# A change to a kernel

A Trainium2 kernel in raw Bass. Each change is traced through the code before it is run; then its result is given, and at the end why.

## The inputs

From the reference program:

~~~python
kernel_name = 'mk_xattn_ffn_d2_seqx_r4_04dcb5'
~~~

The reference program's inputs, by name, type and shape:

~~~text
x: float32 [1, 2048, 256]
ctx_768: float32 [1, 1601, 192]
L0_xattn_Wq: float32 [256, 512]
L0_xattn_Wk: float32 [192, 512]
L0_xattn_Wv: float32 [192, 512]
L0_xattn_Wo: float32 [512, 256]
L0_xattn_bo: float32 [256]
L0_ffn_W_exp: float32 [256, 1024]
L0_ffn_b_exp: float32 [1024]
L0_ffn_up_weights: float32 [10, 512, 2, 2]
L0_ffn_up_bias: float32 [1024]
L0_ffn_down_weights: float32 [10, 512, 2, 2]
L0_ffn_W_con: float32 [1024, 256]
L0_ffn_b_con: float32 [256]
L0_ffn_down_bias: float32 [256]
L1_xattn_Wq: float32 [256, 512]
L1_xattn_Wk: float32 [192, 512]
L1_xattn_Wv: float32 [192, 512]
L1_xattn_Wout: float32 [512, 256]
L1_xattn_bout: float32 [256]
L1_ffn_wqkv: float32 [2, 256, 1536]
L1_ffn_q_scale: float32 [2, 64]
L1_ffn_k_scale: float32 [2, 64]
L1_ffn_wo: float32 [2, 512, 256]
L1_ffn_ln_g: float32 [2, 256]
L1_ffn_ln_b: float32 [2, 256]
L1_ffn_w1: float32 [2, 256, 1364]
L1_ffn_b1: float32 [2, 1364]
L1_ffn_w2: float32 [2, 682, 256]
L1_ffn_b2: float32 [2, 256]
~~~

## The kernel

This version passes the check below. Parts that the changes do not touch are left out, as marked.

~~~python
import numpy as np
import concourse.bass as bass
from concourse import mybir
from contextlib import ExitStack
F32 = mybir.dt.float32
F32R = mybir.dt.float32r
BF16 = mybir.dt.bfloat16
ALU = mybir.AluOpType
ACT = mybir.ActivationFunctionType
AX = mybir.AxisListType
P = 128
NQ = 2048
D = 256
DT = D // P
NC_ = 1601
DC = 192
HEADS, DH = 8, 64
INNER = HEADS * DH
PAIRS = HEADS // 2
CH = 512
NCH = NQ // CH
KT = -(-NC_ // P)
# ... lines 23 to 25 left out
HT0 = HID0 // P
STAGES = 10
WITHIN = 7
# ... lines 29 to 32 left out
NEG = -1e30
# ... lines 34 to 37 left out
class Scope:
# ... lines 39 to 47 left out
    def sb(self, name, shape, dt=F32):
        return self.stack.enter_context(self.nc.sbuf_tensor(f"{self.tag}_{name}", shape, dt))
    def over(self, name, at, shape, dt):
        return self.nc.alloc_sbuf_tensor_at(f"{self.tag}_{name}", shape, dt, offset=at)
    def ps(self, name, shape, dt=F32):
        return self.stack.enter_context(self.nc.psum_tensor(f"{self.tag}_{name}", shape, dt))
    def sem(self, name):
        self.sems.append(self.nc.alloc_semaphore(f"{self.tag}_{name}"))
        return self.sems[-1]
    def block(self):
        return self.stack.enter_context(self.nc.Block())
class Norm:
    def __init__(self, s, src, dst, ones_mean, eps, banks, source_ready=None):
        self.src, self.dst, self.ones_mean, self.eps, self.banks = src, dst, ones_mean, eps, banks
# ... lines 62 to 65 left out
        self.mean_ps = s.ps("mean", [P, banks, CH])
# ... lines 67 to 86 left out
    def variance(self, pe, c):
        pe.wait_ge(self.squared, c + 1)
        if c >= self.banks:
            pe.wait_ge(self.std_done, c - self.banks + 1)
        for k in range(DT):
            last = pe.matmul(self.var_ps[:, c % self.banks, :], self.ones_mean[:, :], self.sq[:, c % 2, k, :],
                             start=k == 0, stop=k == DT - 1)
        last.then_inc(self.var_done, 1)
    def centre(self, dve, c):
        dve.wait_ge(self.mean_done, c + 1)
        b = c % self.banks
        dve.tensor_tensor(self.dst[:, :, self.chunk(c)], self.src[:, :, self.chunk(c)],
                          self.mean_ps[:, b:b + 1, :].broadcast_to([P, DT, CH]), ALU.subtract).then_inc(self.centred, 1)
    def square(self, act, c):
        act.wait_ge(self.centred, c + 1)
        if c >= 2:
            act.wait_ge(self.var_done, c - 1)
        act.activation(self.sq[:, c % 2, :, :], self.dst[:, :, self.chunk(c)], ACT.Square).then_inc(self.squared, 1)
    def root(self, act, c):
        act.wait_ge(self.var_done, c + 1)
        if c >= 2:
            act.wait_ge(self.rstd_done, c - 1)
        act.activation(self.std[:, c % 2, :], self.var_ps[:, c % self.banks, :], ACT.Sqrt,
                       bias=self.eps[:, 0:1]).then_inc(self.std_done, 1)
    def invert(self, dve, c):
        dve.wait_ge(self.std_done, c + 1)
        if c >= 2:
            dve.wait_ge(self.normed, c - 1)
        dve.reciprocal(self.rstd[:, c % 2, :], self.std[:, c % 2, :]).then_inc(self.rstd_done, 1)
    def scale_all(self, pool):
        for c in range(NCH):
            pool.wait_ge(self.rstd_done, c + 1)
            pool.wait_ge(self.squared, c + 1)
# ... lines 120 to 151 stand in the diff
        for h in range(2):
            eng.dma_start(dst[h * DH:(h + 1) * DH, 1, :], src[P:DC, :]).then_inc(done, 16)
    eng.dma_start(w[:, :, 1, :], wq.rearrange("(k p) n -> p k n", p=P)).then_inc(done, 16)
    eng.wait_ge(done, 16 * 7)
def load_phase(nc, x, ctx, ident, ones_mean, ones64, eps, resid, ctx_t, hn, *weights):
    xv = x.rearrange("b (t p) d -> p (b t) d", p=P)
    TX = NQ // P
    with Scope(nc, "load") as s:
# ... lines 160 to 169 left out
        groups = []
# ... lines 171 to 176 left out
        norm = Norm(s, resid, hn, ones_mean, eps, 2, (taken, lambda c: DT * (c + 1)))
# ... lines 178 to 180 left out
        block = s.block()
        @block.sync
        def _(sp):
            for i in range(4):
                sp.dma_start(xin[:, 4 * i:4 * i + 4, :], xv[:, 4 * i:4 * i + 4, :]).then_inc(x_in[i], 16)
            load_attention_weights(sp, w_in, *weights)
# ... lines 187 to 215 left out
        def _(act):
            for at, dims in ((slice(0, DC), slice(0, DC)), (slice(DC, 2 * P), slice(P, DC))):
                act.dma_start(cin[:, 0:KT - 1, at], ctx[0, 0:(KT - 1) * P, dims].rearrange("(t p) d -> p t d", p=P)).then_inc(c_in, 16)
                act.dma_start(cin[0:LASTK, KT - 1, at], ctx[0, (KT - 1) * P:NC_, dims]).then_inc(c_in, 16)
            for c in range(NCH):
                norm.square(act, c)
                norm.root(act, c)
        @block.vector
        def _(dve):
            for n, (src, k, rows, tiles) in enumerate(groups):
# ... lines 226 to 228 left out
                dve.tensor_copy(dst[0:rows, k, t0:t0 + toks],
                                tp[0:rows, n % 4, :, :].rearrange("p j q -> p (j q)")[:, 0:toks]).then_inc(taken, 1)
# ... lines 231 to 238 left out
CHUNKS = PAIRS * NCH
STEPS = CHUNKS * KT
VPAIRS = -(-KT // 2)
RINGS = 3
QBUFS = 3
PBUFS = 6
AHEAD = 3
MIDWAY = .5
KD_STEPS = (2, 2, 2, 1)
VALUES_AFTER = {1: 2, 4: 3, 6: 2, 8: 2, 10: 2, 12: 2}
SUMS_AFTER = 4
# ... lines 250 to 255 stand in the diff
    maxima = lambda g: [("max", g, qt, j) for j in range(4) for qt in range(4)]
    def group(g):
        p, u = divmod(g - 1, NCH)
        keys = units(p + 1, u) if p + 1 < PAIRS else []
# ... lines 260 to 274 left out
    first = units(0, 4)
# ... lines 276 to 301 left out
    for n in range(STEPS + 2):
# ... lines 303 to 308 left out
        if t in VALUES_AFTER and (g or t > 1):
# ... lines 310 to 312 left out
            if valued > STEPS - KT + LAST_ADDED:
                done = max(valued - VALUES_AFTER[t], STEPS - KT + LAST_ADDED)
# ... lines 315 to 317 left out
            fill(n + 1)
        if g and g < CHUNKS:
            if t == SUMS_AFTER:
                out.append(("sums", g - 1, 0, 0))
            if t == DIVIDE_AT:
# ... lines 323 to 329 stand in the diff
        k_hi = [s.sb(f"k_hi{b}", [P, KEYW], F32R) for b in range(2)]
        kd_hi = [s.sb(f"kd_hi{b}", [P, KEYW], F32R) for b in range(2)]
# ... lines 332 to 345 left out
        st = s.ps("st", [P, 2, 2, CH])
        av = s.ps("av", [P, CH])
        ring = s.ps("ring", [P, RINGS, CH])
        consts_set = s.sem("consts_set")
        v_made, v_copied = s.sem("v_made"), s.sem("v_copied")
        ring_full, ring_read, sums_copied = s.sem("ring_full"), s.sem("ring_read"), s.sem("sums_copied")
        cast, k_copied, kd_made, kd_halved, kd_done = s.sem("cast"), s.sem("k_copied"), s.sem("kd_made"), s.sem("kd_halved"), s.sem("kd_done")
        topped, turned, shift_in = s.sem("topped"), s.sem("turned"), s.sem("shift_in")
        scored, exped, weighed, summed = s.sem("scored"), s.sem("exped"), s.sem("weighed"), s.sem("summed")
# ... lines 355 to 360 stand in the diff
        order = attention_order()
        units = {op[1:]: n for n, op in enumerate(op for op in order if op[0] == "project")}
        k_units = {op[1:]: n for n, op in enumerate(op for op in order if op[0] == "half")}
        slots, slot_reads, reads, kd_steps = {}, [], 0, 0
        reads_at, kd_at = {}, {}
        for op in order:
# ... lines 367 to 382 left out
            if op[0] in ("max", "turn"):
                slots[op] = len(slot_reads)
                for _ in range(2 if op[0] == "max" else 1):
                    reads += 1
                    slot_reads.append((ring_read, reads))
# ... lines 388 to 390 left out
        def k_block(u):
# ... lines 392 to 397 stand in the diff
                    sp.wait_ge(ring_read, reads_at[op])
# ... lines 399 to 401 left out
                if kind == "divide":
# ... lines 403 to 408 stand in the diff
        def _(pool):
            pool.memset(shift[:, :, :].bitcast(F32), 0.0).then_inc(consts_set, 1)
            pool.memset(ones_r[:, :].bitcast(F32), 1.0).then_inc(consts_set, 1)
            for kind, n, _, _ in order:
                if kind == "scores":
# ... lines 414 to 416 left out
                    rows = key_rows(t)
                    pool.wait_ge(exped, n + 1)
                    if t == 1:
                        if g >= 2:
                            pool.wait_ge(ring_full, slots[("sums", g - 2, 0, 0)] + 1)
# ... lines 422 to 425 left out
                    pool.tensor_tensor(psum_p[0:rows, g % 2, :, :], probs[0:rows, n % PBUFS, :, :], a[0:rows],
                                       ALU.add).then_inc(summed, 1)
# ... lines 428 to 651 left out
        self.o_dram, self.wo, self.bo, self.resid, self.banks = o_dram, wo, bo, resid, banks
        self.w = s.sb("o_w", [P, PAIRS, D])
        self.bias = s.sb("o_bias", [P, DT])
        self.o = s.sb("o", [P, PAIRS, NQ])
        self.ps = s.ps("o_ps", [P, banks, CH])
        self.w_in = s.sem("o_w_in")
        self.bias_in = s.sem("o_bias_in")
        self.o_in = [s.sem(f"o_in{c}") for c in range(NCH)]
        self.made = s.sem("o_made")
        self.added = s.sem("o_added")
    def load_chunk(self, sp, c):
        if c == 0:
            sp.dma_start(self.w[:, :, :], self.wo.rearrange("(k p) d -> p k d", p=P)).then_inc(self.w_in, 16)
        sp.dma_start(self.o[:, :, c * CH:(c + 1) * CH],
                     self.o_dram[:, c * CH:(c + 1) * CH].rearrange("(k p) q -> p k q", p=P)).then_inc(self.o_in[c], 16)
        if c == 0:
            sp.dma_start(self.bias[:, :], self.bo.rearrange("(k p) -> p k", p=P), allow_slow_non_contiguous=True).then_inc(self.bias_in, 16)
# ... lines 669 to 677 left out
        last = pe.matmul(self.ps[:, n % self.banks, :], self.w[:, k, m * P:(m + 1) * P], self.o[:, k, c * CH:(c + 1) * CH],
                         start=k == 0, stop=k == PAIRS - 1)
# ... lines 680 to 686 left out
        part = self.resid[:, m, c * CH:(c + 1) * CH]
        dve.scalar_tensor_tensor(part, self.ps[:, n % self.banks, :], self.bias[:, m:m + 1], part,
                                 ALU.add, ALU.add).then_inc(self.added, 1)
def output_phase(nc, tag, o_dram, wo, bo, resid, resid_dram, dst, ones_mean, eps, for_layers):
    with Scope(nc, tag) as s:
# ... lines 692 to 694 left out
        norm = Norm(s, resid, dst, ones_mean, eps, 2, (out.added, lambda c: DT * (c + 1)))
        block = s.block()
# ... lines 697 to 719 left out
        def _(act):
            for c in range(NCH):
                norm.square(act, c)
                norm.root(act, c)
        @block.vector
        def _(dve):
            for c in range(NCH + 1):
# ... lines 727 to 731 left out
                if c:
                    norm.invert(dve, c - 1)
            constants.convert_sel(dve)
        @block.gpsimd
        def _(pool):
# ... lines 737 to 958 stand in the diff
        parts = lambda name, shape: [s.sb(f"{name}_{n}", shape, F32R) for n in ("hi", "lo")]
        up_w = parts("up_w", [P, DT, HID0])
        down_w = parts("down_w", [P, HT0, D])
# ... lines 962 to 965 left out
        ps = s.ps("ps", [P, 2, CH])
        made = s.sem("made")
        gelued = s.sem("gelued")
        out_done = s.sem("out_done")
        added = s.sem("added")
# ... lines 971 to 973 left out
        norm = Norm(s, resid, hn, ones_mean, eps, 1, (added, lambda c: DT * (c + 1)))
        block = s.block()
        TERMS = ((0, 0), (1, 0), (0, 1))
        @block.sync
        def _(sp):
            sp.wait_ge(w_split, 4)
            load_attention_weights(sp, next_in, *next_weights)
# ... lines 981 to 1049 left out
            def add(n):
                c, m = divmod(n, DT)
                dve.wait_ge(out_done, n + 1)
                part = resid[:, m, c * CH:(c + 1) * CH]
                dve.scalar_tensor_tensor(part, ps[:, m, :], b_out[:, m:m + 1], part, ALU.add, ALU.add).then_inc(added, 1)
# ... lines 1055 to 1081 left out
        def _(pool):
            norm.scale_all(pool)
UNITS = 2 * PAIRS
# ... lines 1085 to 1087 left out
HALF = DH // 2
GROUP = 32
GROUPS = P // GROUP
# ... lines 1091 to 1122 left out
        norm = sq[:, 0, :]
# ... lines 1124 to 1129 left out
        low = s.sb("low", [P, 4, 2])
# ... lines 1131 to 1137 left out
        hn = s.over("hn", hn_at, [P, DT, CH], F32)
# ... lines 1139 to 1144 left out
        ring = banks[:, 0:2, :]
# ... lines 1146 to 1148 left out
        sem = s.sem
        small_in, v_zero, table_in = sem("small_in"), sem("v_zero"), sem("table_in")
        wo_in, w1_in, w2_in = sem("wo_in"), sem("w1_in"), sem("w2_in")
        ring_full, n2_full, st_full, tp_full, av_done = sem("ring_full"), sem("n2_full"), sem("st_full"), sem("tp_full"), sem("av_done")
# ... lines 1153 to 1165 left out
        block = s.block()
# ... lines 1167 to 1186 left out
                sem, count = {"P": (squared, UNITS), "V": (v_copied, WPC), "B": (qk_done, UNITS)}[kind]
# ... lines 1188 to 1332 left out
            def mean(c, l):
                pe.wait_ge(mid_done, DT * (c + 1))
                back_free(pe, c, 0)
                for k in range(DT):
                    last = pe.matmul(back[:, 0, :], ones_mean[:, :], y_mid[:, k, toks(c, l, k)], start=k == 0, stop=k == DT - 1)
                last.then_inc(back_full, 1)
            def variance(c):
                pe.wait_ge(hsquared, c + 1)
                back_free(pe, c, 1)
                for k in range(DT):
                    last = pe.matmul(back[:, 1, :], ones_mean[:, :], gel[:, k, :], start=k == 0, stop=k == DT - 1)
                last.then_inc(back_full, 1)
# ... lines 1345 to 1518 left out
                    dve.scalar_tensor_tensor(inv_parts[:, :], inv_head[:, :].bitcast(F32), cst["low"][:, 0:1], norm,
                                             ALU.mult, ALU.add).then_inc(inv_split, 1)
# ... lines 1521 to 1634 left out
def tables():
    t = np.arange(NQ, dtype=np.float32)
    half = np.arange(0, DH, 2, dtype=np.float32)
# ... lines 1638 to 1642 left out
    rotary = np.stack([np.tile(m.T, (4, 1)) for m in four], axis=1).astype(np.float32)
# ... lines 1644 to 1646 left out
    first = np.where((i < j) | (j < 0), NEG, 0.0).astype(np.float32)
    masks = np.stack([band, first], axis=1)
    p = np.arange(P)
    sel = np.zeros((P, UNITS, GROUP), np.float32)
    sel_t = np.zeros((P, UNITS, P), np.float32)
    for u in range(UNITS):
        for first in (0, GROUP // 2):
            col = first + 2 * (u // GROUPS) + p // DH
# ... lines 1655 to 1666 stand in the diff
        self.sel_t = s.sb("sel_t", [P, UNITS, P])
        self.loaded, self.sel_in, self.qkv_in, self.converted = [s.sem(n) for n in ("loaded", "sel_in", "qkv_in", "converted")]
        self.sel_done = s.sem("sel_done")
    def load(self, sp):
        sp.dma_start(self.sel_t[:, :, :], self.a["c_sel_t"]).then_inc(self.sel_in, 16)
        sp.dma_start(self.cst["low"][:, :], self.a["c_low"]).then_inc(self.loaded, 16)
        for i, n in enumerate(("mask", "mask_first")):
            sp.dma_start(self.cst[n][:, :], self.a["c_masks"][:, i, :]).then_inc(self.loaded, 16)
        sp.dma_start(self.cst["sel"][:, :, :], self.a["c_sel"]).then_inc(self.loaded, 16)
# ... lines 1676 to 1696 left out
        dve.tensor_copy(self.cst["sel_t"][:, :, :], self.sel_t[:, :, :]).then_inc(self.sel_done, 1)
# ... lines 1698 to 1700 left out
    cst = {"sel": s.sb("sel", [P, UNITS, GROUP]), "low": s.sb("low", [P, 1]),
           "sel_t": s.sb("sel_t", [P, UNITS, P], F32R), "mask": s.sb("mask", [P, 2 * WIN]),
           "mask_first": s.sb("mask_first", [P, 2 * WIN]), "scales": s.sb("scales", [P, LAYERS, 2, 2]),
           "table": s.sb("table", [P, 4, CH]),
           "ident": ident, "tables": a["c_rotary"]}
# ... lines 1706 to 1723 left out
        block = s.block()
        @block.gpsimd
        def _(pool):
            for c in range(NCH):
                part = slice(c * CH, (c + 1) * CH)
                pool.tensor_tensor(y[:, :, part], a[:, :, part], b[:, :, part], ALU.add).then_inc(summed, 1)
# ... lines 1730 to 1739 left out
        def _(dve):
            for n in range(TX // 2):
                dve.wait_ge(turned, n + 1)
                dve.tensor_copy(o[:, 2 * n:2 * n + 2, :].rearrange("p j d -> p (j d)"),
                                tp[:, n, :, :, :].rearrange("p j k q -> p (j k q)")).then_inc(copied, 1)
        @block.sync
        def _(sp):
            ov = out.rearrange("b (t p) d -> p (b t) d", p=P)
            for n in range(4):
                sp.wait_ge(copied, 2 * (n + 1))
                sp.dma_start(ov[:, 4 * n:4 * n + 4, :], o[:, 4 * n:4 * n + 4, :]).then_inc(stored, 16)
            sp.wait_ge(stored, 64)
def transformer_kernel(nc, a, out):
    with Scope(nc, "all") as s:
        ident = s.sb("ident", [P, P])
        ones_mean = s.sb("ones_mean", [P, P])
        ones64 = s.sb("ones64", [P, DH])
        eps = s.sb("eps", [P, 1])
        resid_at = -(-nc.sbuf_base // 32) * 32
        resid = s.sb("resid", [P, DT, NQ])
        o_dram = nc.dram_tensor("o_scratch", (INNER, NQ), F32, kind="Internal").ap()
        with Scope(nc, "ctx") as s1:
            ctx_t = s1.sb("ctx_t", [P, 2, NC_ + 1])
            hn = s1.sb("hn", [P, DT, NQ])
            with Scope(nc, "bf") as s2:
                w_up = s2.sb("w_up", [P, DT, HID0])
                w_down = s2.sb("w_down", [P, HT0, D])
                b_up = s2.sb("b_up", [P, HT0])
# ... lines 1768 to 1778 stand in the diff
        store_phase(nc, resid, y, ident, out)
_INS = ["x", "ctx_768", "L0_xattn_Wq", "L0_xattn_Wk", "L0_xattn_Wv", "L0_xattn_Wo", "L0_xattn_bo",
        "L0_ffn_W_exp", "L0_ffn_b_exp", "L0_ffn_up_weights", "L0_ffn_up_bias", "L0_ffn_down_weights",
        "L0_ffn_W_con", "L0_ffn_b_con", "L0_ffn_down_bias",
# ... lines 1783 to 1789 stand in the diff
    from concourse import mybir as _mybir
# ... lines 1791 to 1800 left out
~~~

## The check

Each version is built for the chip and then run in the instruction-level simulator with its race detector on. The run must end, and the outputs must be finite and agree with the reference within bounds. A version can fail by a data race, a semaphore race, a deadlock, NaN or inf, wrong values, a read of memory that it has not written, or a refusal by the build. The simulator fills memory that was never written with NaN and refuses most reads of bytes that still belong to an earlier tile.

## Change 1, to the kernel above

~~~diff
--- before.py
+++ after.py
@@ -120,32 +120,6 @@
             part = self.dst[:, :, self.chunk(c)]
             pool.tensor_tensor(part, part, self.rstd[:, c % 2:c % 2 + 1, :].broadcast_to([P, DT, CH]),
                                ALU.mult).then_inc(self.normed, 1)
-def norm_phase(nc, tag, src, dst, ones_mean, eps):
-    with Scope(nc, tag) as s:
-        norm = Norm(s, src, dst, ones_mean, eps, 2)
-        block = s.block()
-        @block.tensor
-        def _(pe):
-            norm.mean(pe, 0)
-            for c in range(1, NCH):
-                norm.mean(pe, c)
-                norm.variance(pe, c - 1)
-            norm.variance(pe, NCH - 1)
-        @block.scalar
-        def _(act):
-            for c in range(NCH):
-                norm.square(act, c)
-                norm.root(act, c)
-        @block.vector
-        def _(dve):
-            norm.centre(dve, 0)
-            for c in range(1, NCH):
-                norm.centre(dve, c)
-                norm.invert(dve, c - 1)
-            norm.invert(dve, NCH - 1)
-        @block.gpsimd
-        def _(pool):
-            norm.scale_all(pool)
 def load_attention_weights(eng, done, w, wv_sb, wq, wk, wv):
     for dst, src in ((w[:, :, 0, :], wk), (wv_sb, wv)):
         eng.dma_start(dst[:, 0, :], src[0:P, :]).then_inc(done, 16)
@@ -250,6 +224,7 @@
 INVERT_AT = (6, 8, 10, 12)
 DIVIDE_AT = 12
 LAST_ADDED = 8
+LAST_PAIR = CHUNKS - NCH
 def attention_order():
     units = lambda p, u: [("project", p, u, 0), ("split", p, u, 0)]
     query = lambda g: units(g // NCH, 4 + g % NCH) if g < CHUNKS else []
@@ -323,7 +298,7 @@
                 out.append(("divide", g - 1, 0, 0))
     g = CHUNKS - 1
     return out + [("sums", g, 0, 0)] + [("invert", g, i, 0) for i in range(4)] + [("divide", g, 0, 0)]
-def attention_phase(nc, tag, hn, ctx_t, w, wv, o_dram, ident, ones64):
+def attention_phase(nc, tag, hn, ctx_t, w, wv, o_dram, ident, ones64, ahead=None):
     with Scope(nc, tag) as s:
         q_hi = [s.sb(f"q_hi{b}", [P, CH], F32R) for b in range(QBUFS)]
         q_lo = [s.sb(f"q_lo{b}", [P, CH], F32R) for b in range(QBUFS)]
@@ -355,6 +330,7 @@
         av_copied = s.sem("av_copied")
         inverted, outed = s.sem("inverted"), s.sem("outed")
         o_stored = [s.sem(f"o_stored{i}") for i in range(2)]
+        ahead_in = s.sem("ahead_in")
         v_bank = lambda t: st[:, (t // 2) % 2, t % 2, :]
         halves = [slice(h * DH, (h + 1) * DH) for h in range(2)]
         block = s.block()
@@ -392,6 +368,9 @@
             return slice(KCOLS[u][0], sum(KCOLS[u]))
         @block.sync
         def _(sp):
+            if ahead:
+                out_w, out_w_src, first_rows = ahead
+                sp.dma_start(out_w, out_w_src.rearrange("(k p) d -> p k d", p=P)).then_inc(ahead_in, 16)
             for op in order:
                 kind, g, _, _ = op
                 if kind == "turn":
@@ -403,6 +382,12 @@
                     p, c = divmod(g, NCH)
                     sp.wait_ge(outed, g + 1)
                     sp.dma_start(o_dram[p * P:(p + 1) * P, c * CH:(c + 1) * CH], o_sb[:, g % 2, :]).then_inc(o_stored[g % 2], 16)
+                    if ahead and g == LAST_PAIR + 1:
+                        sp.wait_ge(o_stored[LAST_PAIR % 2], 16 * (LAST_PAIR // 2 + 1))
+                        for k in range(PAIRS):
+                            sp.dma_start(first_rows[k], o_dram[k * P:(k + 1) * P, 0:CH]).then_inc(ahead_in, 16)
+            if ahead:
+                sp.wait_ge(ahead_in, 16 * (PAIRS + 1))
             for i in range(2):
                 sp.wait_ge(o_stored[i], 16 * CHUNKS // 2)
         @block.gpsimd
@@ -737,222 +722,333 @@
             constants.convert_masks(pool)
             constants.split_weights(pool)
             norm.scale_all(pool)
-def fold_items():
+def across_items():
     across = range(WITHIN, STAGES)
-    items = [("across", 1, st, t) for st in reversed(across) for t in range(HT0)]
-    for i in range(WITHIN):
-        items += [("within", d, st, t) for d, st in ((1, WITHIN - 1 - i), (0, i)) for t in range(HT0)]
-    return items + [("across", 0, st, t) for st in across for t in range(HT0)]
-def butterfly_phase(nc, a, ident, w_up, b_up, w_down, b_out, *attended):
+    return [(1, st, t) for st in reversed(across) for t in range(HT0)] + [(0, st, t) for st in across for t in range(HT0)]
+def stage_columns(st):
+    return 4 * HT0 * ((1 << st) - 1), 4 * HT0 << st
+def mid_phase(nc, a, ident, w_up, b_up, w_down, b_out, o_dram, o_first, o_w, bo, resid, hn, ones_mean, eps):
     up_w, down_w = a["L0_ffn_up_weights"], a["L0_ffn_down_weights"]
     WD = D + 1
-    ROWS = WITHIN * HT0
-    with Scope(nc, "fold") as s:
+    with Scope(nc, "mid") as s:
         exp = s.sb("exp", [P, DT, HID0])
-        x = [[s.sb(f"x{d}{i}", [P, HT0, WD if d == 0 else D]) for i in range(2)] for d in range(2)]
-        perm = s.sb("perm", [P, WITHIN, P])
-        pick = s.sb("pick", [P, WITHIN, P])
-        rows = s.sb("rows", [ROWS, 2, P // 2, 4])
-        sorted_w = s.sb("sorted", [ROWS, 4, 2, P // 2])
-        sides = s.sb("sides", [P, WITHIN, 4, HT0])
-        factor = s.sb("factor", [P, WITHIN, 4, HT0])
+        exp_t = s.sb("exp_t", [P, HT0, WD])
+        exp_u = s.sb("exp_u", [P, HT0, WD])
+        con = [s.sb(f"con{i}", [P, HT0, D]) for i in range(2)]
+        hot = s.sb("hot", [P // 2, WITHIN, 2, P])
+        pairs = s.sb("pairs", [P // 2, 2, sum(stage_columns(WITHIN - 1))])
+        grown = s.sb("grown", [P, 2, CH])
+        within = [s.sb(f"within{d}", [P, HT0, P]) for d in range(2)]
+        within_t = s.sb("within_t", [P, HT0, P])
         big = s.sb("big", [P, 2, (STAGES - WITHIN) * 4, 4])
         tmp = s.sb("tmp", [P, 4, WD])
         biases = s.sb("biases", [P, DT, 2])
         upb = s.sb("upb", [P, HT0])
+        o = s.sb("o", [P, PAIRS, NQ - CH])
+        o_bias = s.sb("o_bias", [P, DT])
         ring = s.ps("ring", [P, 4, CH])
-        turned_w = s.ps("turned_w", [P, 4, ROWS])
-        picked = s.ps("picked", [P, WITHIN, 4, HT0])
-        con_in, big_in, exp_in, rows_in, const_in, bias_in = [s.sem(n) for n in ("con_in", "big_in", "exp_in", "rows_in", "const_in", "bias_in")]
-        ring_full, ring_read, kept, combined = s.sem("ring_full"), s.sem("ring_read"), s.sem("kept"), s.sem("combined")
-        sorted_done, turned_done, sides_done, picked_done, factor_done = [
-            s.sem(n) for n in ("sorted_done", "turned_done", "sides_done", "picked_done", "factor_done")]
-        out_done = s.sem("out_done")
-        out = Output(s, *attended, 2)
+        o_ps = s.ps("o_ps", [P, 2, CH])
+        con_in, big_in, exp_in, pairs_in, hot_in, bias_in, o_bias_in = [
+            s.sem(n) for n in ("con_in", "big_in", "exp_in", "pairs_in", "hot_in", "bias_in", "o_bias_in")]
+        o_in = [s.sem(f"o_in{c}") for c in range(1, NCH)]
+        ring_full, dve_freed, act_freed = s.sem("ring_full"), s.sem("dve_freed"), s.sem("act_freed")
+        kept, combined, grew = s.sem("kept"), s.sem("combined"), s.sem("grew")
+        made, added = s.sem("made"), s.sem("added")
+        norm = Norm(s, resid, hn, ones_mean, eps, 1, (added, lambda c: DT * (c + 1)))
         block = s.block()
-        items = fold_items()
+        items = across_items()
         number = {item: n for n, item in enumerate(items)}
-        within = [item for item in items if item[0] == "within"]
-        FIRST = items.index(within[0])
-        IN = 4
-        PIECES = NCH * DT * PAIRS
-        LATER = 8
-        AHEAD = 16
-        def pieces_after(n):
-            return AHEAD + (n + 1) * (PIECES - AHEAD - LATER) // len(within)
+        DOWN = HT0 * (STAGES - WITHIN)
+        EXP, UP_W, DOWN_W, UP, TURNED, DOWN_OUT, UP_OUT = 0, 4, 8, 12, 20, 22, 26
+        def bank_free(pe, r):
+            if r < 4:
+                return
+            if UP <= r - 4 < TURNED:
+                pe.wait_ge(dve_freed, (r - 4) // 2 * 2 + 2)
+            elif r - 4 < UP:
+                pe.wait_ge(dve_freed, r - 3)
+            else:
+                pe.wait_ge(act_freed, r - 3 - TURNED)
+        def source(item):
+            d, st, t = item
+            i = (st - WITHIN) % 2
+            if d:
+                return con[i], con[1 - i]
+            return (None, exp_u) if st == WITHIN else (exp_u, exp_t) if i else (exp_t, exp_u)
         def done_before(item):
-            kind, d, st, t = item
-            prev = st - 1 if d == 0 else st + 1
-            if not 0 <= prev < STAGES:
+            d, st, t = item
+            prev = st + 1 if d else st - 1
+            if (d, prev, HT0 - 1) not in number:
                 return 0
-            return number[("within" if prev < WITHIN else "across", d, prev, t)] + 1
-        def source(item):
-            kind, d, st, t = item
-            if kind == "within":
-                return x[d][1], (w_down if d == 1 and st == 0 else x[d][1])
-            i = (st - WITHIN) % 2
-            return (x[0][1 - i], x[0][i]) if d == 0 else (x[1][i], x[1][1 - i])
+            return number[(d, prev, HT0 - 1)] + 1
         def factors(item):
-            kind, d, st, t = item
-            if kind == "within":
-                return [factor[:, st, 2 * d + i, t:t + 1] for i in range(2)]
+            d, st, t = item
             b = st - WITHIN
             side, pair = (t >> b) & 1, ((t >> (b + 1)) << b) + t % (1 << b)
             own, other = (side, side), ((side, 1 - side) if d == 0 else (1 - side, side))
             return [big[:, d, 4 * b + pair, 2 * i + j:2 * i + j + 1] for i, j in (own, other)]
+        def stage_bank(st, half=0):
+            n = 2 * HT0 << st
+            return (0, 2 * HT0 * ((1 << st) - 1), n) if st < WITHIN - 2 else (st - WITHIN + 3 + half, 0, CH)
         @block.sync
         def _(sp):
             slow = dict(allow_slow_non_contiguous=True)
-            out.load_chunk(sp, 0)
-            for d, w in enumerate((up_w, down_w)):
-                sp.dma_start(rows[:, d, :, :], w[0:WITHIN].rearrange("s (t k) i j -> (s t) k (i j)", t=HT0)).then_inc(rows_in, 16)
-            sp.dma_start(x[1][0][:, :, :], a["L0_ffn_W_con"].rearrange("(t p) d -> p t d", p=P)).then_inc(con_in, 16)
+            sp.dma_start(con[1][:, :, :], a["L0_ffn_W_con"].rearrange("(t p) d -> p t d", p=P)).then_inc(con_in, 16)
             for d, w in ((1, down_w), (0, up_w)):
                 sp.dma_start(big[:, d, :, :], w[WITHIN:].rearrange("s (k p) i j -> (s k) p (i j)", p=P).rearrange("n p e -> p n e"),
                              **slow).then_inc(big_in, 16)
+            sp.dma_start(o_bias[:, :], bo.rearrange("(k p) -> p k", p=P), **slow).then_inc(o_bias_in, 16)
             sp.dma_start(exp[:, :, :], a["L0_ffn_W_exp"].rearrange("(k p) h -> p k h", p=P)).then_inc(exp_in, 16)
-            sp.dma_start(pick[:, :, :], a["c_pick"]).then_inc(const_in, 16)
-            out.load_chunk(sp, 1)
-            sp.dma_start(perm[:, :, :], a["c_perm"]).then_inc(const_in, 16)
-            sp.dma_start(x[0][1][:, :, D:WD], a["L0_ffn_b_exp"].rearrange("(t p a) -> p t a", p=P, a=1), **slow).then_inc(bias_in, 16)
+            for c in range(1, NCH):
+                sp.dma_start(o[:, :, (c - 1) * CH:c * CH], o_dram[:, c * CH:(c + 1) * CH].rearrange("(k p) q -> p k q", p=P)).then_inc(o_in[c - 1], 16)
+            sp.dma_start(exp_t[:, :, D:WD], a["L0_ffn_b_exp"].rearrange("(t p a) -> p t a", p=P, a=1), **slow).then_inc(bias_in, 16)
             sp.dma_start(upb[:, :], a["L0_ffn_up_bias"].rearrange("(t p) -> p t", p=P), **slow).then_inc(bias_in, 16)
             for i, n in enumerate(("L0_ffn_b_con", "L0_ffn_down_bias")):
                 sp.dma_start(biases[:, :, i], a[n].rearrange("(t p) -> p t", p=P), **slow).then_inc(bias_in, 16)
-            for c in range(2, NCH):
-                out.load_chunk(sp, c)
         @block.tensor
         def _(pe):
-            for i in range(AHEAD // 2):
-                out.product(pe, i)
-            pe.wait_ge(exp_in, 16)
-            for n in range(IN):
-                for j in range(4):
-                    t, k = 2 * n + j // 2, j % 2
-                    last = pe.transpose(ring[:, n, j * P:(j + 1) * P], exp[:, k, t * P:(t + 1) * P], ident[:, :])
-                last.then_inc(ring_full, 1)
-            pe.wait_ge(sorted_done, 6)
-            for i in range(4):
-                last = pe.transpose(turned_w[:, i, :], sorted_w[:, i, :, :].rearrange("r s k -> r (s k)"), ident[0:ROWS, 0:ROWS])
-            last.then_inc(turned_done, 1)
-            pe.wait_ge(const_in, 32)
-            pe.wait_ge(sides_done, 4)
-            for st in range(WITHIN):
-                last = pe.matmul(picked[:, st, :, :].rearrange("p i t -> p (i t)"), pick[:, st, :],
-                                 sides[:, st, :, :].rearrange("p i t -> p (i t)"), start=True, stop=True)
-            last.then_inc(picked_done, 1)
-            for i in range(AHEAD // 2, AHEAD):
-                out.product(pe, i)
-            done = AHEAD
-            for n, item in enumerate(within):
-                _, d, st, t = item
-                r = IN + n
-                if n < 4:
-                    pe.wait_ge(ring_read, n + 1)
-                else:
-                    pe.wait_ge(combined, FIRST + n - 3)
-                if done_before(item):
-                    pe.wait_ge(combined, done_before(item))
-                else:
-                    pe.wait_ge(ring_read, IN)
-                    pe.wait_ge(bias_in, 64)
-                src, _ = source(item)
-                wd = WD if d == 0 else D
-                pe.matmul(ring[:, r % 4, 0:wd], perm[:, st, :], src[:, t, :], start=True, stop=True).then_inc(ring_full, 1)
-                for i in range(done, pieces_after(n)):
-                    out.product(pe, i)
-                done = pieces_after(n)
-            for i in range(done, PIECES):
-                out.product(pe, i)
-            for n in range(IN):
-                k, half = divmod(n, 2)
-                pe.wait_ge(combined, len(items) if half else len(items) - 4)
-                for j in range(4):
-                    t = 4 * half + j
-                    last = pe.transpose(ring[:, n, j * P:(j + 1) * P], x[0][0][:, t, k * P:(k + 1) * P], ident[:, :])
-                last.then_inc(out_done, 1)
+            def out_product(c, m):
+                n = DT * c + m
+                if c and m == 0:
+                    pe.wait_ge(o_in[c - 1], 16)
+                if n >= 2:
+                    pe.wait_ge(added, n - 1)
+                for k in range(PAIRS):
+                    rows = o_first[k] if c == 0 else o[:, k, (c - 1) * CH:c * CH]
+                    last = pe.matmul(o_ps[:, n % 2, :], o_w[:, k, m * P:(m + 1) * P], rows, start=k == 0, stop=k == PAIRS - 1)
+                last.then_inc(made, 1)
+            def turn_exp():
+                pe.wait_ge(exp_in, 16)
+                for n in range(4):
+                    for j in range(4):
+                        t, k = 2 * n + j // 2, j % 2
+                        last = pe.transpose(ring[:, n, j * P:(j + 1) * P], exp[:, k, t * P:(t + 1) * P], ident[:, :])
+                    last.then_inc(ring_full, 1)
+            def spread_weights(d):
+                first = DOWN_W if d else UP_W
+                if d == 0:
+                    pe.wait_ge(hot_in, 16)
+                    pe.wait_ge(pairs_in, 16 * 2 * WITHIN)
+                for st in range(WITHIN):
+                    groups = P // 2 >> st
+                    at, size = stage_columns(st)
+                    weights = pairs[0:groups, d, at:at + size].rearrange("h (n j) -> h n j", j=2)
+                    for half in range(2 if st == WITHIN - 1 else 1):
+                        bank, col, n = stage_bank(st, half)
+                        if st in (0, WITHIN - 2, WITHIN - 1):
+                            bank_free(pe, first + bank)
+                        for j in range(2):
+                            last = pe.matmul(ring[:, bank, col:col + n], hot[0:groups, st, j, :], weights[:, half * CH:half * CH + n, j],
+                                             start=j == 0, stop=j == 1)
+                        if st >= WITHIN - 3:
+                            last.then_inc(ring_full, 1)
+            def apply_up(half):
+                for t in range(4 * half, 4 * half + 4):
+                    r = UP + t
+                    if t == 0:
+                        pe.wait_ge(grew, WITHIN)
+                        pe.wait_ge(bias_in, 64)
+                    bank_free(pe, r)
+                    pe.matmul(ring[:, r % 4, 0:WD], within[0][:, t, :], exp_t[:, t, :], start=True, stop=True).then_inc(ring_full, 1)
+            def turn_down():
+                pe.wait_ge(grew, 2 * WITHIN)
+                for n in range(2):
+                    r = TURNED + n
+                    bank_free(pe, r)
+                    for j in range(4):
+                        last = pe.transpose(ring[:, r % 4, j * P:(j + 1) * P], within[1][:, 4 * n + j, :], ident[:, :])
+                    last.then_inc(ring_full, 1)
+            def apply_down():
+                pe.wait_ge(combined, DOWN)
+                for n in range(4):
+                    r = DOWN_OUT + n
+                    bank_free(pe, r)
+                    pe.wait_ge(act_freed, n // 2 + 1)
+                    for j in range(2):
+                        t = 2 * n + j
+                        last = pe.matmul(ring[:, r % 4, j * D:(j + 1) * D], within_t[:, t, :], con[0][:, t, :], start=True, stop=True)
+                    last.then_inc(ring_full, 1)
+            def turn_up():
+                for n in range(4):
+                    k, half = divmod(n, 2)
+                    r = UP_OUT + n
+                    bank_free(pe, r)
+                    pe.wait_ge(combined, len(items) if half else len(items) - 4)
+                    for j in range(4):
+                        t = 4 * half + j
+                        last = pe.transpose(ring[:, r % 4, j * P:(j + 1) * P], exp_u[:, t, k * P:(k + 1) * P], ident[:, :])
+                    last.then_inc(ring_full, 1)
+            out_product(0, 0)
+            out_product(0, 1)
+            turn_exp()
+            spread_weights(0)
+            norm.mean(pe, 0)
+            out_product(1, 0)
+            out_product(1, 1)
+            spread_weights(1)
+            norm.variance(pe, 0)
+            apply_up(0)
+            norm.mean(pe, 1)
+            out_product(2, 0)
+            apply_up(1)
+            out_product(2, 1)
+            turn_down()
+            norm.variance(pe, 1)
+            norm.mean(pe, 2)
+            out_product(3, 0)
+            apply_down()
+            out_product(3, 1)
+            norm.variance(pe, 2)
+            norm.mean(pe, 3)
+            turn_up()
+            norm.variance(pe, 3)
         @block.scalar
         def _(act):
-            for m, item in enumerate(items):
-                kind, d, st, t = item
-                if m >= 4:
-                    act.wait_ge(combined, m - 3)
-                if m == 0:
-                    act.wait_ge(con_in, 16)
-                    act.wait_ge(big_in, 32)
-                if kind == "within" and m == FIRST:
-                    act.wait_ge(factor_done, 1)
-                if done_before(item):
-                    act.wait_ge(combined, done_before(item))
-                elif d == 0:
-                    act.wait_ge(ring_read, IN)
-                    act.wait_ge(bias_in, 64)
-                src, _ = source(item)
-                wd = WD if d == 0 else D
-                act.activation(tmp[:, m % 4, 0:wd], src[:, t, :], ACT.Copy, scale=factors(item)[0]).then_inc(kept, 1)
+            for st in range(WITHIN):
+                for d, w in enumerate((up_w, down_w)):
+                    groups = P // 2 >> st
+                    at, size = stage_columns(st)
+                    act.dma_start(pairs[0:groups, d, at:at + size].rearrange("h (t e) -> h t e", t=HT0),
+                                  w[st].rearrange("(t h l) i j -> h t (l i j)", t=HT0, h=groups)).then_inc(pairs_in, 16)
+                if st == 0:
+                    act.dma_start(hot[:, :, :, :], a["c_hot"]).then_inc(hot_in, 16)
+            def keep(st, d, tiles=range(HT0)):
+                for t in tiles:
+                    item = (d, st, t)
+                    m = number[item]
+                    if m >= 4:
+                        act.wait_ge(combined, m - 3)
+                    if m == 0:
+                        act.wait_ge(con_in, 16)
+                        act.wait_ge(big_in, 32)
+                    if done_before(item):
+                        act.wait_ge(combined, done_before(item))
+                    src, _ = source(item)
+                    wd = D if d else WD
+                    if src is None:
+                        act.wait_ge(ring_full, UP + t + 1)
+                        rows = ring[:, (UP + t) % 4, 0:wd]
+                    else:
+                        rows = src[:, t, :]
+                    act.activation(tmp[:, m % 4, 0:wd], rows, ACT.Copy, scale=factors(item)[0]).then_inc(kept, 1)
+            def take(r, dst):
+                act.wait_ge(ring_full, r + 1)
+                act.activation(dst, ring[:, r % 4, :], ACT.Copy).then_inc(act_freed, 1)
+            keep(9, 1)
+            keep(8, 1)
+            norm.square(act, 0)
+            keep(7, 1)
+            norm.root(act, 0)
+            keep(7, 0, range(4))
+            norm.square(act, 1)
+            keep(7, 0, range(4, HT0))
+            for n in range(2):
+                take(TURNED + n, within_t[:, 4 * n:4 * n + 4, :].rearrange("p t c -> p (t c)"))
+            norm.root(act, 1)
+            keep(8, 0)
+            norm.square(act, 2)
+            for n in range(4):
+                take(DOWN_OUT + n, w_down[:, 2 * n:2 * n + 2, :].rearrange("p t d -> p (t d)"))
+            keep(9, 0)
+            norm.root(act, 2)
+            norm.square(act, 3)
+            for n in range(4):
+                k, half = divmod(n, 2)
+                take(UP_OUT + n, w_up[:, k, half * CH:(half + 1) * CH])
+            norm.root(act, 3)
         @block.vector
         def _(dve):
-            def combine(m, item):
-                kind, d, st, t = item
-                src, dst = source(item)
-                wd = WD if d == 0 else D
-                dve.wait_ge(kept, m + 1)
-                if kind == "within":
-                    n = m - FIRST
-                    dve.wait_ge(ring_full, IN + n + 1)
-                    partner = ring[:, (IN + n) % 4, 0:wd]
-                else:
+            def combine(st, d, tiles=range(HT0)):
+                for t in tiles:
+                    item = (d, st, t)
+                    m = number[item]
+                    src, dst = source(item)
+                    wd = D if d else WD
+                    other = t ^ (1 << (st - WITHIN))
                     if m == 0:
                         dve.wait_ge(con_in, 16)
                         dve.wait_ge(big_in, 32)
-                    last_stage = ("across" if d or st > WITHIN else "within", d, st + (1 if d else -1), HT0 - 1)
-                    if last_stage in number:
-                        dve.wait_ge(combined, number[last_stage] + 1)
-                    partner = src[:, t ^ (1 << (st - WITHIN)), :]
-                dve.scalar_tensor_tensor(dst[:, t, :], partner, factors(item)[1], tmp[:, m % 4, 0:wd],
-                                         ALU.mult, ALU.add).then_inc(combined, 1)
-            def sort_weights():
-                dve.wait_ge(rows_in, 32)
-                for d in range(2):
-                    v = rows[:, d, :, :].rearrange("r k e -> r e k")
-                    own, other = sorted_w[:, 2 * d, :, :], sorted_w[:, 2 * d + 1, :, :]
-                    dve.tensor_copy(own, v[:, 0:4:3, :]).then_inc(sorted_done, 1)
-                    for side in range(2):
-                        e = 1 + (side ^ d)
-                        dve.tensor_copy(other[:, side, :], v[:, e, :]).then_inc(sorted_done, 1)
-            sort_weights()
-            for n in range(AHEAD // 2 // PAIRS):
-                out.add(dve, n)
-            for m, item in enumerate(items):
-                if m == 8:
-                    for n in range(IN):
-                        dve.wait_ge(ring_full, n + 1)
-                        dve.tensor_copy(x[0][1][:, 2 * n:2 * n + 2, 0:D], ring[:, n, :].rearrange("p (t d) -> p t d", t=2)).then_inc(ring_read, 1)
-                if m == 12:
-                    dve.wait_ge(turned_done, 1)
-                    for i in range(4):
-                        dve.tensor_copy(sides[:, :, i, :], turned_w[:, i, :].rearrange("p (s t) -> p s t", t=HT0)).then_inc(sides_done, 1)
-                if m == 20:
-                    dve.wait_ge(picked_done, 1)
-                    dve.tensor_copy(factor[:, :, :, :], picked[:, :, :, :]).then_inc(factor_done, 1)
-                if m == FIRST:
-                    for n in range(2, AHEAD // PAIRS):
-                        out.add(dve, n)
-                    dve.wait_ge(factor_done, 1)
-                combine(m, item)
-                if m >= FIRST + 2:
-                    before = pieces_after(min(m - FIRST - 3, len(within) - 1)) // PAIRS
-                    now = pieces_after(min(m - FIRST - 2, len(within) - 1)) // PAIRS
-                    if m == len(items) - 1:
-                        now = NCH * DT
-                    for n in range(before, now):
-                        out.add(dve, n)
+                    dve.wait_ge(kept, m + 1)
+                    if done_before(item):
+                        dve.wait_ge(combined, done_before(item))
+                    if src is None:
+                        dve.wait_ge(ring_full, UP + max(t, other) + 1)
+                        partner = ring[:, (UP + other) % 4, 0:wd]
+                    else:
+                        partner = src[:, other, :]
+                    last = dve.scalar_tensor_tensor(dst[:, t, :], partner, factors(item)[1], tmp[:, m % 4, 0:wd],
+                                                    ALU.mult, ALU.add).then_inc(combined, 1)
+                    if src is None:
+                        dve.wait_ge(combined, m + 1)
+                        dve.sem_inc(dve_freed, 1)
+            def grow(d):
+                first = DOWN_W if d else UP_W
+                for st in range(WITHIN):
+                    bank, col, n = stage_bank(st)
+                    fill = first + max(0, min(st, WITHIN - 2) - WITHIN + 3) + (1 if st == WITHIN - 1 else 0)
+                    low = 1 << st
+                    if st in (0, WITHIN - 2):
+                        dve.wait_ge(ring_full, fill + 1)
+                    if st == WITHIN - 1:
+                        dve.wait_ge(ring_full, first + 4)
+                        spread = ring[:, bank:bank + 2, :].rearrange("p b n -> p (b n)")
+                    else:
+                        spread = ring[:, bank, col:col + n]
+                    spread = spread.rearrange("p (t l o) -> p t o l", t=HT0, o=2)
+                    size = 2 * HT0 * low
+                    out = within[d][:, :, :].rearrange("p t c -> p (t c)") if st == WITHIN - 1 else grown[:, st % 2, 0:size]
+                    out = out.rearrange("p (t o l) -> p t o l", t=HT0, o=2)
+                    if st == 0:
+                        if d:
+                            dve.wait_ge(grew, WITHIN)
+                        last = dve.tensor_copy(out, spread)
+                    else:
+                        dve.wait_ge(grew, WITHIN * d + st)
+                        before = grown[:, (st - 1) % 2, 0:size // 2].rearrange("p (t l) -> p t l", t=HT0)
+                        last = dve.tensor_tensor(out, spread, before.unsqueeze(2).broadcast_to([P, HT0, 2, low]), ALU.mult)
+                    last.then_inc(grew, 1)
+                    if st >= WITHIN - 3:
+                        dve.wait_ge(grew, WITHIN * d + st + 1)
+                        dve.sem_inc(dve_freed, 2 if st == WITHIN - 1 else 1)
+            def add(c):
+                for m in range(DT):
+                    n = DT * c + m
+                    if n == 0:
+                        dve.wait_ge(o_bias_in, 16)
+                    dve.wait_ge(made, n + 1)
+                    part = resid[:, m, c * CH:(c + 1) * CH]
+                    dve.scalar_tensor_tensor(part, o_ps[:, n % 2, :], o_bias[:, m:m + 1], part, ALU.add, ALU.add).then_inc(added, 1)
+            add(0)
+            combine(9, 1)
+            for n in range(4):
+                dve.wait_ge(ring_full, n + 1)
+                dve.tensor_copy(exp_t[:, 2 * n:2 * n + 2, 0:D], ring[:, n, :].rearrange("p (t d) -> p t d", t=2)).then_inc(dve_freed, 1)
+            norm.centre(dve, 0)
+            grow(0)
+            add(1)
+            combine(8, 1)
+            grow(1)
+            combine(7, 1)
+            norm.invert(dve, 0)
+            norm.centre(dve, 1)
+            combine(7, 0, range(4))
+            combine(7, 0, range(4, HT0))
+            add(2)
+            norm.invert(dve, 1)
+            norm.centre(dve, 2)
+            combine(8, 0)
+            add(3)
+            combine(9, 0)
+            norm.invert(dve, 2)
+            norm.centre(dve, 3)
             dve.wait_ge(combined, len(items))
-            dve.tensor_tensor(b_up[:, :], x[0][0][:, :, D], upb[:, :], ALU.add)
+            dve.tensor_tensor(b_up[:, :], exp_u[:, :, D], upb[:, :], ALU.add)
+            dve.wait_ge(bias_in, 64)
             dve.tensor_tensor(b_out[:, :], biases[:, :, 0], biases[:, :, 1], ALU.add)
-            for n in range(IN):
-                k, half = divmod(n, 2)
-                dve.wait_ge(out_done, n + 1)
-                dve.tensor_copy(w_up[:, k, half * CH:(half + 1) * CH], ring[:, n, :])
+            norm.invert(dve, 3)
+        @block.gpsimd
+        def _(pool):
+            norm.scale_all(pool)
 def butterfly_ffn_phase(nc, hn, w_up, b_up, w_down, b_out, resid, ones_mean, eps, *next_weights):
     STAGED = 4
     with Scope(nc, "ffn0") as s:
@@ -1655,12 +1751,10 @@
             sel[p, u, col] = 1.0
             sel_t[GROUP * (u % GROUPS) + col, u, p] = 1.0
     low = -(p % GROUP >= GROUP // 2).astype(np.float32).reshape(P, 1)
-    perm = np.zeros((P, WITHIN, P), np.float32)
-    pick = np.zeros((P, WITHIN, P), np.float32)
+    hot = np.zeros((P // 2, WITHIN, 2, P), np.float32)
     for st in range(WITHIN):
-        perm[p, st, p ^ (1 << st)] = 1.0
-        pick[((p >> st) & 1) * (P // 2) + ((p >> (st + 1)) << st) + p % (1 << st), st, p] = 1.0
-    return {"c_perm": perm, "c_pick": pick, "c_rotary": rotary, "c_masks": masks, "c_sel": sel, "c_sel_t": sel_t, "c_low": low}
+        hot[p >> (st + 1), st, (p >> st) & 1, p] = 1.0
+    return {"c_hot": hot, "c_rotary": rotary, "c_masks": masks, "c_sel": sel, "c_sel_t": sel_t, "c_low": low}
 class Constants:
     def __init__(self, s, a, cst, y, y_mid, wqkv):
         self.a, self.cst, self.y, self.y_mid, self.wqkv = a, cst, y, y_mid, wqkv
@@ -1768,11 +1862,12 @@
                 b_out = s2.sb("b_out", [P, DT])
                 att_w = w_up[:, :, :].rearrange("p k (i n) -> p k i n", i=2)
                 att_wv = w_down[:, 0:HT0 // 2, :].rearrange("p (k i) d -> p k (i d)", k=2)
+                out_w = w_down[:, HT0 // 2:HT0, :]
+                first_rows = [att_wv[:, 0, :], att_wv[:, 1, :], att_w[:, 0, 0, :], att_w[:, 1, 0, :]]
                 att_in = lambda l: [a[f"L{l}_xattn_W{n}"] for n in "qkv"]
                 load_phase(nc, a["x"], a["ctx_768"], ident, ones_mean, ones64, eps, resid, ctx_t, hn, att_w, att_wv, *att_in(0))
-                attention_phase(nc, "att0", hn, ctx_t, att_w, att_wv, o_dram, ident, ones64)
-                butterfly_phase(nc, a, ident, w_up, b_up, w_down, b_out, o_dram, a["L0_xattn_Wo"], a["L0_xattn_bo"], resid)
-                norm_phase(nc, "ln1", resid, hn, ones_mean, eps)
+                attention_phase(nc, "att0", hn, ctx_t, att_w, att_wv, o_dram, ident, ones64, (out_w, a["L0_xattn_Wo"], first_rows))
+                mid_phase(nc, a, ident, w_up, b_up, w_down, b_out, o_dram, first_rows, out_w, a["L0_xattn_bo"], resid, hn, ones_mean, eps)
                 butterfly_ffn_phase(nc, hn, w_up, b_up, w_down, b_out, resid, ones_mean, eps, att_w, att_wv, *att_in(1))
                 attention_phase(nc, "att1", hn, ctx_t, att_w, att_wv, o_dram, ident, ones64)
         y = gated_layers(nc, s, a, o_dram, resid, resid_at, ident, ones_mean, eps)
@@ -1783,7 +1878,7 @@
         "L1_xattn_Wq", "L1_xattn_Wk", "L1_xattn_Wv", "L1_xattn_Wout", "L1_xattn_bout",
         "L1_ffn_wqkv", "L1_ffn_q_scale", "L1_ffn_k_scale", "L1_ffn_wo", "L1_ffn_ln_g", "L1_ffn_ln_b",
         "L1_ffn_w1", "L1_ffn_b1", "L1_ffn_w2", "L1_ffn_b2"]
-_CONSTS = ["c_perm", "c_pick", "c_rotary", "c_masks", "c_sel", "c_sel_t", "c_low"]
+_CONSTS = ["c_hot", "c_rotary", "c_masks", "c_sel", "c_sel_t", "c_low"]
 def kernel(**inputs):
     import numpy as _np
     import concourse.bacc as _bacc
~~~

### Trace

1. The hunks in order.
   - `norm_phase` is removed.
   - `LAST_PAIR = CHUNKS - NCH` is added, which is 12.
   - `attention_phase` takes `ahead`. It gains semaphore `ahead_in`, a DMA of Wo into `out_w`, four DMAs from `o_dram` into `first_rows`, and a final wait.
   - `butterfly_phase` becomes `mid_phase`. It has new buffers `hot`, `pairs`, `grown`, `within`, `within_t`, `o` and PSUM `o_ps` (2 banks), plus `Norm` with 1 bank each for mean and variance; PSUM `ring` (4 banks) stays.
   - `c_hot` replaces `c_perm` and `c_pick`.
   - The caller defines `out_w = w_down[:, HT0 // 2:HT0, :]` and `first_rows` inside `att_wv` and `att_w`.

2. Store ordering in attention. Chunks with column block 0 are g = 0, 4, 8, 12, all even. At g = 13 the queue waits for `o_stored[0]` ≥ 16·(6+1) = 112. Stores 0, 2, ..., 12 are seven, 112 in all, and store 14 is not yet issued. The count therefore cannot be filled by a later transfer, and reading `o_dram[..., 0:CH]` is ordered.

3. `ahead_in` counts five DMAs and is waited at 16·5 = 80, once. The Trainium skill on DMA wants the full increment before data is trusted, and this wait gives it. `out_w` occupies w_down tiles 4..7, while the attention weights `att_wv` occupy tiles 0..3, so the early load does not touch them.

4. Do `first_rows` overwrite weights still in use? They cover `att_wv` and the key half of `att_w`. The write follows `outed` ≥ 14. In `group(g)`, keys for pair p+1 are requested only while p+1 < 4, so the last are requested in g ≤ 12. The projection reader lines are left out; the printed schedule puts them earlier on the tensor queue.

5. Space. `mid` per partition in bytes: exp 8192, exp_t 8224, exp_u 8224, con 16384, hot 7168, pairs 2·4064·4 = 32512, grown 4096, within 8192, within_t 4096, big 384, tmp 4112, o 24576, and Norm's sq, std, rstd about 16384. That is about 142.6 KB. Outside it lie resid 16384, ctx_t 12816, hn 16384, w_up and w_down 16384, and constants about 1.3 KB, which is 63.3 KB. The total is near 206000 against about 212,800, so it fits. PSUM is 4+2+1+1 = 8 banks, exactly full.

6. Spread banks. Stages 0..4 sit in bank 0 at columns 0, 16, 48, 112, 240 with sizes 16, 32, 64, 128, 256, ending at 496. Stage 5 fills bank 1, and stage 6 fills banks 2 and 3. Groups open and close one after another, and a later `start` clears bits rather than data, so finished columns stay. `ring_full` rises at stages 4, 5, 6, 6, four times per direction, which matches UP_W = 4, DOWN_W = 8 and UP = 12.

7. Ring reuse. `dve_freed` gets 4 from the exp copies, 4 from each `grow`, and 8 from `combine(7, 0)`, giving 20. For r = 12 the wait is ≥ 9, met by the stage 4 step of `grow(1)`. For r = 16 it is 12//2·2+2 = 14, after tiles 0 and 1, both of which read banks 0 and 1. For r = 22 it is 20. For r = 24 it is `act_freed` ≥ 1, and for r = 26 it is ≥ 3. These match the bank's last reader.

8. Is there a cycle?
   - PE `mean(0)` needs `add(0)`, which is first on the vector queue. `spread_weights(0)` needs the exp copies, which come before `centre(0)`.
   - `variance(0)` needs `square(act, 0)`, after `keep(8, 1)`, whose `combine` follows `grow(0)` and `add(1)`; those need spread 0 and products 2 and 3, all earlier on PE.
   - `apply_up(1)` needs tiles 0 and 1 combined, after `centre(1)`, which needs `mean(1)`, earlier on PE.
   - `mean(2)` needs `add(2)`, which needs products 4 and 5, both earlier.
   - `turn_up` needs `combined` 44, after `add(3)`, which needs product 7, earlier on PE.
   
   No cycle appears.

9. The weights' storage in `mid_phase`: `o_w` is w_down[:, 4:8, :] and `o_first` lies in w_down[:, 0:4, :] and w_up[:, :, 0:512]. The phase also writes its results there. The writers are `take(DOWN_OUT + n, w_down[:, 2 * n:2 * n + 2, :]...)` and `take(UP_OUT + n, w_up[...])`. Is every read of `o_w` finished before the first `take` into tiles 4..7? The PE order is `out_product(3, 0)`, `apply_down()`, `out_product(3, 1)`.

10. By numbers: `apply_down` with n = 2 makes r = 24 and raises `ring_full` to 25. ScalarE's `take(24, w_down[:, 4:6, :])` waits only for `ring_full` ≥ 25. n = 3 raises it to 26, and `take(25)` writes tiles 6..7. After that PE issues `out_product(3, 1)`, which reads `self-same` tiles through `o_w[:, k, m * P:(m + 1) * P]`, k = 0..3, m = 1, columns 128..255 of tiles 4..7. ScalarE writes all 256 columns.

11. Can another wait close it? Before these takes ScalarE passes `square(act, 2)`, which needs `centred` 3, hence `mean(pe, 2)`, earlier on PE than product 7. `keep(8, 0)` needs only `combined`. Nothing there depends on `made` 8. In the other direction, product 7 waits only for `added` ≥ 6, given by `add(2)`, before `combine(8, 0)`. Neither side waits for the other. The overlap is unordered in both directions, and if ScalarE is first, product 7 multiplies by folded down weights instead of Wo.

12. The other reuses. `o_first` is read only by products 0 and 1; `take(22)` follows `ring_full` 23, raised later on the same queue, where the Trainium skill on PSUM says matmuls complete in program order. The w_up takes follow `ring_full` ≥ 27, after product 7. Those are closed.

13. Forecast: counts, space and progress hold, but ScalarE's writes of w_down tiles 4..7 and the last output product's reads of `o_w` have no ordering on any schedule. The race detector should report this first; wrong values would be the consequence where the takes win.

Verdict before the run: it fails with a data race (chance of passing: 4 in 100).

### Result

The version read memory that it had not written, or went out of bounds.

~~~text
RuntimeError: Attempt to read data for sbuf tensor mid_con0 (id: 50) accessed memory that's potentially conflicting with
  - load_cin (line 49, 
~~~

## Trying a fix

The message, cut after `load_cin`, says that a read of `mid_con0` met bytes belonging to an earlier tensor. W_con is loaded into `con[1]`, but the added line `return con[i], con[1 - i]` gives stage 9, where `i` is 0, the source `con[0]`, which nothing has written. The three stages would also finish in `con[1]`, while `apply_down` multiplies `con[0]`. Reversing the pair gives 1 to 0, 0 to 1, 1 to 0, which suits both ends; moving the load alone would leave the end wrong. The up side already agrees: it ends in `exp_u`, which `turn_up` reads. Steps 9 to 11 found a separate fault, still unreached: `take(24)` and `take(25)` overwrite `o_w` unordered with product 7. Issuing that product before `apply_down()` orders its reads before `ring_full` 25.

~~~diff
--- before.py
+++ after.py
@@ -774,5 +774,5 @@
             i = (st - WITHIN) % 2
             if d:
-                return con[i], con[1 - i]
+                return con[1 - i], con[i]
             return (None, exp_u) if st == WITHIN else (exp_u, exp_t) if i else (exp_t, exp_u)
         def done_before(item):
@@ -897,6 +897,6 @@
             norm.mean(pe, 2)
             out_product(3, 0)
+            out_product(3, 1)
             apply_down()
-            out_product(3, 1)
             norm.variance(pe, 2)
             norm.mean(pe, 3)
~~~

Every down stage now reads a written buffer, and the result lies where `apply_down` reads it. Product 7 waits for `added` 6, given by `add(2)`, which needs nothing from `apply_down`, so the swap adds no cycle; counts and space stay unchanged. The remaining risk is in left-out lines of `Norm` and attention, and in ScalarE and VectorE reading one `ring` bank together during stage 7 of the up side, should the check object to two reads. Chance of passing: 84 in 100.

The patched version failed with a data race.

~~~text
PsumBankConflict: PSUM bank conflict (core 0): DVE READ(mid_ring) and the earlier Activation READ(mid_ring) both use PSUM bank 1, partitions 0-31, and nothing orders them: the earlier instruction is Activation instruction #368 and engine DVE is only synchronized with Activation instructions through #367. Two engines may not access one 2048-byte PSUM bank within the same 32-partition quadrant at the same time, reads included and whether or not their bytes overlap (here partitions 0-127 on Activation and 0-127 on DVE): the bank is one single-ported RAM per partition and the hardware does not arbitrate. On trn2 the NEFF runs to completion and NRT reports TRAINIUM_NC_ERROR_TYPE_PSUM_COLLISION (NRT_EXEC_COMPLETED_WITH_ERR, code 1004), a colliding read can return corrupted data and a colliding Activation or DVE write is mostly dropped; measured for every pairing of a PE write, an Activation read or write and a DVE read or write in one block, clean across quadrants and across banks. Order the two with a semaphore wait, or put them on different banks. (neuron-cc's scheduler fences such pairs
~~~

### A second try, on top of the first

The run passed the unwritten read of `mid_con0`, so that fault is gone; the one that now shows is new, and the first try's forecast had named it only as a risk. In `combine(7, 0, ...)`, `src` is None and tile t reads bank `(UP + other) % 4`. `UP` is 12, so tile 0 reads bank 1, the message's bank. ScalarE's keep of tile 1 reads bank 1 too, but the vector queue has waited only for `kept` m + 1, the keep of tile 0; likely those are Activation instructions #368 and #367. Tiles 2, 4 and 6 have the same slip. An odd tile's wait already covers its partner's keep. The repair chosen here makes an even tile wait for its partner's keep as well. Waiting in `combine` does so for every pair without moving a bank.

~~~diff
--- before.py
+++ after.py
@@ -969,5 +969,5 @@
                         dve.wait_ge(con_in, 16)
                         dve.wait_ge(big_in, 32)
-                    dve.wait_ge(kept, m + 1)
+                    dve.wait_ge(kept, m + 1 + (max(t, other) - t if src is None else 0))
                     if done_before(item):
                         dve.wait_ge(combined, done_before(item))
~~~

Each even tile now waits for `kept` m + 2, so both ScalarE reads of a pair precede both VectorE reads. No cycle arises: the partner's keep waits only for `combined` m - 2, and both tiles of a pair are kept in one `keep` call. PE refills a pair's banks only after `dve_freed` covers both combines, and the later takes follow those refills. The remaining risk is a hidden fault in left-out lines or in the values. Chance of passing: 85 in 100.

The patched version passed the check.

The pass bears out both the `con` order and the `kept` wait; the patched version was not run on a chip. The patch cures the faults and gives up the overlap of an even tile's combine with its partner's keep. The product 7 swap was never tested alone. The second try calls the bank conflict new; it was already in change 1, whose run stopped at the read of `con[0]`. The last forecast says that the partner's keep "waits only for `combined` m - 2"; it also waits for `ring_full` at `UP + t + 1`, which the tensor queue raises without needing that pair's combines.

## Why change 1 failed

The rule that decides the first fault comes from the check: most reads of bytes still owned by an earlier tile are refused, this one included. `con_in` reaching 16 covers the load into `con[1]` and says nothing about `con[0]`. In the kernel before the change, `W_con` went into `x[1][0]`, and `(x[1][i], x[1][1 - i])` read that buffer first.

A chip would be harmed too. By this code it would fold leftover bytes into the down weights. `combine(9, 1)` would also overwrite the loaded `con[1]` unused (not run).

The second fault has its rule in the Trainium skill on PSUM: two engines may not access one bank and quadrant at once, and two reads count. A wait on data readiness is therefore not enough; every other engine's read of the same bank and quadrant has to be ordered as well. Before the change ScalarE's keeps read `x` in SBUF and VectorE alone read the `ring` banks, so no such pair could meet.

The trace in hindsight. No step traced which `con` buffer each stage reads. Step 5 counted its 16384 bytes, and step 9 followed `take` without asking which `con` held `W_con`. Putting st = 9 into `source` beside the load would have shown it.

Steps 9 to 11 found a real fault by the code, ScalarE's `take` against `out_product(3, 1)`, though no run reported it. The patched version closes it by queue order: the product is issued before `apply_down()`, so `ring_full` 25 comes after its reads. Step 13 ranked this race first although `keep(9, 1)` reads `con[0]` much earlier.

Step 7 checked only when PE may refill a bank, not whether the two readers of a bank are ordered. The first try's run reported that collision. In the patched version VectorE waits for the keeps of both tiles of a pair.

To carry over. When a change rewrites a ping-pong of buffers chosen by stage parity, put the first and last stage into the selector and match them with the buffer the DMA fills and the buffer the consumer reads. A wait on the load's semaphore does not show that the right buffer was loaded. Where two engines read one PSUM bank in the same quadrant, order the reads as well as the refill.
